# A change to a kernel

A Trainium2 kernel in Tile. Each change is traced through the code before it is run; then its result is given, and at the end why.

## The inputs

The reference program's inputs, by name, type and shape:

~~~text
x: float32 [384, 1024]
src: int32 [6528]
dst: int32 [6528]
edge_type_5: int32 [6528]
L0_gnn_edge_type_weights: float32 [4]
L0_gnn_wq: float32 [1024, 1024]
L0_gnn_bq: float32 [1024]
L0_gnn_wk: float32 [1024, 1024]
L0_gnn_bk: float32 [1024]
L0_gnn_wv: float32 [1024, 1024]
L0_gnn_bv: float32 [1024]
L0_gnn_wiq: float32 [1024, 1024]
L0_gnn_biq: float32 [1024]
L0_gnn_wik: float32 [1024, 1024]
L0_gnn_bik: float32 [1024]
L0_gnn_wiv: float32 [1024, 1024]
L0_gnn_biv: float32 [1024]
L0_gnn_wo: float32 [1024, 1024]
L0_gnn_bo: float32 [1024]
~~~

## The kernel

This version passes the check below. Parts that the changes do not touch are left out, as marked.

~~~python
from contextlib import ExitStack
import concourse.bass as bass
import concourse.tile as tile
from concourse import mybir
from concourse.masks import make_identity
from concourse._compat import with_exitstack
F32 = mybir.dt.float32
F32R = mybir.dt.float32r
# ... lines 9 to 14 stand in the diff
AX = mybir.AxisListType
N, D, NT, KT, NP = 384, 1024, 3, 8, 8
E = 6528
EC = E // 128
CELLS = N * N
EPS = 1e-5
@with_exitstack
def gnn_kernel(ctx: ExitStack, tc: tile.TileContext, x, edges, erows, etw, wq, wk, wv, wiq, wik, wiv, wo,
               bcol, bo, out):
    nc = tc.nc
    const = ctx.enter_context(tc.tile_pool(name="const", bufs=1))
    big = ctx.enter_context(tc.tile_pool(name="big", bufs=1))
    wpool = ctx.enter_context(tc.tile_pool(name="wpool", bufs=4))
    work = ctx.enter_context(tc.tile_pool(name="work", bufs=2))
    psum = ctx.enter_context(tc.tile_pool(name="psum", bufs=2, space=bass.MemoryType.PSUM))
# ... lines 30 to 52 stand in the diff
    def load(w):
        if w < NCH:
            n, m = chunks[w]
            raw[w] = wpool.tile([128, D], F32, tag="raw", name="raw", bufs=8)
            SP.dma_start(raw[w], W[n][m])
    cols = const.tile([128, 200], F32, name="cols")
    ncol = [0]
    def col(n=1):
# ... lines 61 to 67 stand in the diff
    t_g = {n: col() for n in ("k", "iq", "ik", "o")}
    def wscale(w):
        n = chunks[w][0]
        if n in u_g:
            return u_g[n]
        return u_u[:, unit_of[w]:unit_of[w] + 1]
    def planes_of(w):
        t = wpool.tile([128, 2, D], F16, tag="whl", name="whl", bufs=8)
        whl[w] = t[:, 0, :], t[:, 1, :]
    def hi(w, eng=None, c=slice(0, D)):
        if w < NCH:
            if w not in whl:
                planes_of(w)
            if eng is None:
                ACT.activation(whl[w][0][:, c], raw[w][:, c], AF.Copy, scale=wscale(w))
            else:
                eng.tensor_scalar(whl[w][0][:, c], raw[w][:, c], wscale(w), None, op0=OP.mult)
    def lo(w, eng=None, c=slice(0, D)):
        if w < NCH:
            (eng or DVE).scalar_tensor_tensor(whl[w][1][:, c], raw[w][:, c], wscale(w), whl[w][0][:, c],
# ... lines 88 to 94 stand in the diff
        DVE.tensor_scalar(dst, dst, floor, 2.0 ** -14, op0=OP.max, op1=OP.mult)
# ... lines 96 to 101 stand in the diff
    def bound_scale(i, ps):
        t, u, e = (a[:, i:i + 1] for a in (t_u, u_u, e_u))
# ... lines 104 to 120 stand in the diff
    xn = [xna[:, t * D:(t + 1) * D] for t in range(NT)]
    ert = work.tile([128, N], F32, tag="e", name="er", bufs=EB)
    er = ert[:, :2 * EC].bitcast(I32)
    bc = const.tile([128, 48], F32, name="bc")
    ew = const.tile([128, 4], F32, name="ew")
    ed = const.tile([128, 3 * EC], I32, name="ed")
    ACT.dma_start(ew, etw.partition_broadcast(128))
    for t in range(NT):
        if t == 2:
            load(0)
        SP.dma_start(xt[t], x[t * 128:(t + 1) * 128, :])
    SP.dma_start(er, erows)
    load(1)
    SP.dma_start(ed, edges)
    SP.dma_start(bc, bcol)
    for c in range(2, 7):
        load(c)
    ident = const.tile([128, 128], F32, name="ident")
    make_identity(nc, ident)
    upper = const.tile([128, 128], F32, name="upper")
    epsc, sq, dump, onec = (col() for _ in range(4))
    w8 = col(12)
    ones = onec.bitcast(BF16)[:, 0:1]
    EPSC = 2.0 ** -22
    DVE.memset(epsc, EPS * EPSC)
    ACT.activation(sq, epsc, AF.Exp)
    edge = const.tile([128, 4, EC], F32, name="edge")
# ... lines 148 to 150 left out
    tabs = [dram.tile([CELLS + 128, 1], F32, name=f"tab{g}") for g in range(NTAB)]
    ma = const.tile([128, NT, N], F32, name="ma")
    krow = dram.tile([EC, 128], F32, name="krow")
    zero = work.tile([128, N], F32, tag="e", name="zero", bufs=EB)
    mbt = {}
    def mask_consts():
        POOL.memset(ones, 1.0)
        POOL.memset(upper, 1.0)
        POOL.affine_select(upper, upper, pattern=[[1, 128]], compare_op=OP.is_gt, fill=0.0, base=0,
                           channel_multiplier=-1)
        POOL.iota(dump.bitcast(I32), pattern=[[0, 1]], base=CELLS, channel_multiplier=1)
        POOL.tensor_copy(w8[:, 8:9], dump.bitcast(I32))
        POOL.memset(zero, 0.0)
    def mask_fill():
        POOL.memset(ma, -3.0e38)
        for j in range(NT):
            POOL.tensor_scalar(ma[:, j, j * 128:(j + 1) * 128], ident, 3.0e38, -3.0e38, op0=OP.mult, op1=OP.add)
    def table_clear(g):
        SP.dma_start(tabs[g][:CELLS, :].rearrange("(j p m) o -> p j (m o)", p=128, m=N),
                     zero[:, None, :].to_broadcast([128, NT, N]))
    def mask_keys():
        POOL.tensor_copy(ed.bitcast(F32), ed)
        POOL.tensor_scalar(tmpe[:, 0, :], tmpe[:, 0, :], float(N), None, op0=OP.mult)
        POOL.tensor_tensor(key, tmpe[:, 0, :], tmpe[:, 1, :], OP.add)
    def softplus_a():
        DVE.tensor_scalar(w8[:, 0:4], ew, 0.0, None, op0=OP.max)
        DVE.scalar_tensor_tensor(w8[:, 4:8], ew, -1.0, ew, op0=OP.mult, op1=OP.min)
    def softplus_b():
        ACT.activation(w8[:, 4:8], w8[:, 4:8], AF.Exp)
        ACT.activation(w8[:, 4:8], w8[:, 4:8], AF.Ln, bias=1.0)
        ACT.activation(sq, epsc, AF.Sqrt)
    def softplus_c():
        DVE.tensor_tensor(w8[:, 4:8], w8[:, 4:8], w8[:, 0:4], OP.add)
        DVE.tensor_scalar(w8[:, 4:8], w8[:, 4:8], 8.0, 1.0e-37, op0=OP.mult, op1=OP.max)
    def mask_values():
        t, ty = tmpe[:, 0, :], tmpe[:, 2, :]
        POOL.tensor_scalar(val, ty, 0.0, w8[:, 7:8], op0=OP.is_equal, op1=OP.mult)
        for i in range(4):
            POOL.tensor_scalar(t, ty, float(i + 1), w8[:, 4 + i:5 + i], op0=OP.is_equal, op1=OP.mult)
            POOL.tensor_tensor(val, val, t, OP.add)
    krt = work.tile([128, N], F32, tag="e", name="kr", bufs=EB)
    kf = ert[:, :2 * EC]
    def key_rows():
        POOL.tensor_copy(kf, er)
        POOL.tensor_scalar(kf[:, :EC], kf[:, :EC], float(N), None, op0=OP.mult)
        POOL.tensor_tensor(krt[:, :EC], kf[:, :EC], kf[:, EC:], OP.add)
        SP.dma_start(krow.rearrange("c j -> (c j)").rearrange("(p e) -> p e", p=128), krt[:, :EC])
    rows = {}
    PA = 6
    sc_order = [r * RNG + j for j in range(RNG) for r in range(NTAB)]
    def parts(g):
        return [(r * RNG + g * PA, min(r * RNG + (g + 1) * PA, (r + 1) * RNG)) for r in range(NTAB)]
    krv = {}
    def key_load(g, s):
        if s == 0:
            krv[g] = work.tile([128, 2 * NT * N], F32, tag="pt", name="rows")
        c0, c1 = parts(g)[s]
        dst = krv[g][:, s * PA * 128:(s * PA + c1 - c0) * 128]
        for c in range(c0, c1):
            rows[c] = krv[g][:, (s * PA + c - c0) * 128:(s * PA + c - c0 + 1) * 128]
        SP.dma_start(dst, krow[c0:c1, :].rearrange("c j -> (c j)").partition_broadcast(128))
    def mask_base():
        for j in range(NT):
            d = work.tile([128, N], F32, tag="e", name="d", bufs=EB)
            POOL.tensor_tensor(d[:, :128], ident, w8[:, 7:8].to_broadcast([128, 128]), OP.mult)
# ... lines 216 to 222 stand in the diff
        k, n, i, t0 = (a.rearrange("p (r j) -> p r j", r=NTAB)[:, :, j0:j1] for a in (key, cnt, idx, tmpe[:, 0, :]))
        DVE.scalar_tensor_tensor(t0, n, 2.0 * CELLS, k, op0=OP.mult, op1=OP.add)
        DVE.tensor_scalar(i, t0, w8[:, 8:9], None, op0=OP.min)
    nde, nsc = [0], [0]
    def detects(n):
        for i in range(nde[0], min(EC, nde[0] + n)):
            mask_detect(sc_order[i])
            if i + 1 == NTAB * JI[1]:
                mask_index(JI.pop(0), JI[0])
            nde[0] = i + 1
    def scatters(n):
        for i in range(nsc[0], min(EC, nsc[0] + n)):
            c = sc_order[i]
            POOL.indirect_dma_start(out=tabs[c // RNG],
                                    out_offset=bass.IndirectOffsetOnAxis(ap=idx[:, c:c + 1], axis=0),
                                    in_=val[:, c:c + 1], in_offset=None)
            nsc[0] = i + 1
    def mask_load(g):
        assert nsc[0] == EC
        if g % 2 == 0:
            mbt["t"] = work.tile([128, 2, NT, N], F32, tag="pt", name="mbs")
        mbt[g] = mbt["t"][:, g % 2, :, :]
# ... lines 245 to 251 stand in the diff
        return lnt[:, 24 * t + i:24 * t + i + n]
    def ln_bn(t, h):
        DVE.bn_stats(lnt[:, 80 + 12 * t + 6 * h:86 + 12 * t + 6 * h], xt[t][:, h * 512:(h + 1) * 512])
    def ln_aggr(t):
        DVE.bn_aggr(lcol(t, 0, 2), lnt[:, 80 + 12 * t:92 + 12 * t].rearrange("p (a b) -> p a b", a=2))
        ACT.activation(lcol(t, 2), lcol(t, 1), AF.Sqrt, bias=epsc, scale=EPSC)
        POOL.tensor_scalar(lcol(t, 3), lcol(t, 1), EPSC, EPS * EPSC, op0=OP.mult, op1=OP.add)
    def ln_rstd(t):
        root, vq, inv, rstd = (lcol(t, i) for i in (2, 3, 4, 5))
        DVE.reciprocal(inv, root)
        DVE.scalar_tensor_tensor(root, vq, inv, root, op0=OP.mult, op1=OP.add)
        DVE.reciprocal(rstd, root)
        DVE.tensor_scalar(lcol(t, 6), lcol(t, 0), rstd, -1.0, op0=OP.mult, op1=OP.mult)
    def ln_norm(t, c0, c1, eng):
        src, dst = xt[t][:, c0:c1], xn[t][:, c0:c1]
        if eng is ACT:
            ACT.activation(dst, src, AF.Identity, bias=lcol(t, 6), scale=lcol(t, 5))
        else:
            eng.tensor_scalar(dst, src, lcol(t, 0), lcol(t, 5), op0=OP.subtract, op1=OP.mult)
    def ln_sub(t, c0, c1):
        POOL.tensor_tensor(xn[t][:, c0:c1], xt[t][:, c0:c1], lcol(t, 0).to_broadcast([128, c1 - c0]), OP.subtract)
    def ln_mul(t, c0, c1):
        POOL.tensor_tensor(xn[t][:, c0:c1], xn[t][:, c0:c1], lcol(t, 5).to_broadcast([128, c1 - c0]), OP.mult)
    def ln_turn(t, half):
        ps = lps[t, half] = bank("s" if t < 2 else "g")
        for j in range(4):
# ... lines 278 to 284 stand in the diff
            ACT.activation(hblk(t, half, 0), ps, AF.Relu)
        else:
            eng.tensor_scalar(hblk(t, half, 0), ps, 0.0, None, op0=OP.max)
    def ln_lo(t, half):
        DVE.scalar_tensor_tensor(hblk(t, half, 1), lps[t, half].rearrange("p (k n) -> p k n", k=4), 0.0,
                                 hblk(t, half, 0), op0=OP.max, op1=OP.subtract)
    def warm(n):
        for i in range(n):
            ps = bank("g")
            nc.tensor.transpose(ps[:, :128], ident, ident)
    mask_consts()
    softplus_a()
    softplus_b()
    warm(WARM[0])
    ln_bn(0, 0)
    ln_bn(0, 1)
    ln_aggr(0)
    ln_sub(0, 512, D)
    ln_bn(1, 0)
    ln_rstd(0)
    ln_norm(0, 0, 512, ACT)
    ln_mul(0, 512, D)
    ln_bn(1, 1)
    ln_aggr(1)
# ... lines 309 to 314 left out
    ln_norm(1, 512, D, DVE)
    bound_scale(0, bound_mm(0))
    warm(WARM[1])
    ln_turn(1, 0)
    ln_turn(1, 1)
    ln_hi(0, 0)
    ln_hi(0, 1)
    hi(0, DVE, slice(0, 512))
    hi(0, DVE, slice(512, D))
    ln_bn(2, 0)
    ln_bn(2, 1)
    ln_aggr(2)
    ln_hi(1, 0)
    ln_hi(1, 1)
    lo(0, c=slice(0, 512))
    ln_rstd(2)
    ln_norm(2, 0, 512, ACT)
    ln_norm(2, 512, D, DVE)
    lo(0, c=slice(512, D))
    warm(WARM[2])
    key_rows()
    for s in range(NTAB):
        key_load(0, s)
    mask_keys()
    def mm3(ps, lhi, llo, rhi, rlo, first, last):
        nc.tensor.matmul(ps, lhi, rhi, start=first, stop=False)
        nc.tensor.matmul(ps, lhi, rlo, start=False, stop=False)
# ... lines 342 to 353 stand in the diff
        ln_turn(2, 1)
        ln_hi(2, 0)
        ln_hi(2, 1)
        for t in range(2):
            for h in range(2):
                ln_lo(t, h)
        part(1, 0, 0, 256)
        own_sum(1)
        slot_pe(0, 2)
        part(0, 1, 0, 256)
        part(0, 0, 256, N)
        for h in range(2):
            ln_lo(2, h)
        hi(1)
        lo(1)
        part(1, 0, 256, N)
        slot_pe(0, 5)
        part(0, 1, 256, N)
    vk = home("B")
    vF = vk.rearrange("p (k n) -> p k n", k=KT)
    kT = vk.bitcast(F16).rearrange("p (a k n) -> p a k n", a=2, k=KT)
    vT = home("C", F16, 2 * KT * N).rearrange("p (a k n) -> p a k n", a=2, k=KT)
    qT = home("E", F16, 2 * KT * N).rearrange("p (a k n) -> p a k n", a=2, k=KT)
    fl = {"v": vF}
    pl = {"v": vT, "q": qT}
    BI = {"q": 0, "k": 1, "v": 2, "iq": 3, "ik": 4, "iv": 5}
    amax = {n: col(8) for n in "vqk"}
    top = {n: col() for n in "vqk"}
    t_x, u_x = ({n: col() for n in "vqk"} for _ in range(2))
    B_x, a_x = ({n: col() for n in ("k", "iq", "ik")} for _ in range(2))
    bsum = col(4)
    ksc = col()
    smx8 = col(8)
    ba = {n: col(8) for n in ("k", "iq", "ik")}
    t_A, u_A, t_out, nscale, cc, smx = (col() for _ in range(6))
    sA, bA = col(8), col(8)
    def bias(n):
        return bc[:, BI[n] * 8:BI[n] * 8 + 8]
    def evict(n, m, w, ps):
        if n == "k":
            f = work.tile([128, N], F32, tag="f", name="f", bufs=2)
            h, l = (kT[:, s, m, :] for s in range(2))
            ACT.activation(f, ps[:, :N], AF.Identity, bias=ba[n][:, m:m + 1], scale=2.0 ** -15)
        else:
            f = fl[n][:, m, :]
            ACT.activation(f, ps[:, :N], AF.Identity, bias=bias(n)[:, m:m + 1],
# ... lines 400 to 407 stand in the diff
        DVE.tensor_reduce(top[n], amax[n], axis=AX.X, op=OP.max)
    def x_turn(n):
        ps = bank("s")
        nc.tensor.transpose(ps[:, :128], top[n].to_broadcast([128, 128]), ident)
        return ps
    def x_scale(n, ps):
        DVE.tensor_reduce(top[n], ps[:, :128], axis=AX.X, op=OP.max)
        if n == "k":
            DVE.tensor_scalar(top[n], top[n], t_g[n], 32.0, op0=OP.mult, op1=OP.mult)
        pow2(t_x[n], top[n], 2.0 ** -10)
        DVE.reciprocal(u_x[n], t_x[n])
        if n != "v":
            DVE.tensor_scalar(B_x["i" + n], u_x[n], 2.0 ** -15, None, op0=OP.mult)
        if n == "k":
            DVE.tensor_scalar(ksc, B_x["ik"], t_g[n], 32.0, op0=OP.mult, op1=OP.mult)
    def x_hi(n, k):
        DVE.tensor_scalar(pl[n][:, 0, k, :], fl[n][:, k, :], u_x[n], None, op0=OP.mult)
    def x_lo(n, k):
        DVE.scalar_tensor_tensor(pl[n][:, 1, k, :], fl[n][:, k, :], u_x[n], pl[n][:, 0, k, :],
                                 op0=OP.mult, op1=OP.subtract)
    def bias_sums():
        for i, n in enumerate(("k", "iq", "ik", "iv")):
            ACT.activation(smx8, bias(n), AF.Abs, accum_out=bsum[:, i:i + 1])
    def bias_mm():
        ps = bank("s")
        nc.tensor.matmul(ps[:, 0:4], ones.to_broadcast([128, 128]),
                         bsum.bitcast(BF16).rearrange("p (c two) -> p c two", two=2)[:, :, 1], start=True, stop=True)
# ... lines 435 to 441 stand in the diff
    def g_scale(n, ps):
        DVE.tensor_reduce(smx, ps[:, 0:8], axis=AX.X, op=OP.max)
        if n != "o":
            i = ("k", "iq", "ik").index(n)
            DVE.scalar_tensor_tensor(smx, bsum[:, i:i + 1], B_x[n], smx, op0=OP.mult, op1=OP.add)
        pow2(t_g[n], smx, SMALL if n == "o" else 2.0 ** -10)
        DVE.reciprocal(u_g[n], t_g[n])
        if n != "o":
            DVE.tensor_scalar(a_x[n], u_g[n], B_x[n], None, op0=OP.mult)
            DVE.tensor_scalar(ba[n], bias(n), a_x[n], None, op0=OP.mult)
    def common_scale():
        DVE.tensor_tensor(cc, a_x["iq"], a_x["ik"], OP.mult)
        DVE.reciprocal(nscale, cc)
# ... lines 455 to 461 stand in the diff
        DVE.tensor_scalar(smx, smx, t_x["v"], 2.0 ** 30, op0=OP.mult, op1=OP.mult)
# ... lines 463 to 469 stand in the diff
    def out_scale():
        DVE.tensor_tensor(t_out, t_A, t_g["o"], OP.mult)
    own_at = {0: [2], 1: [3, 4], 2: [5, 6], 3: [7, 8], 4: [9]}
    hi_at = {1: [2], 2: [3], 3: [4, 5], 4: [6], 5: [7]}
# ... lines 474 to 493 stand in the diff
            q.pop(0)()
# ... lines 495 to 509 stand in the diff
    def slot_extra(w):
        if w in X_AT:
            x_top(X_AT[w])
        for n, k in PL_AT.get(w, []):
            x_hi(n, k)
            x_lo(n, k)
        if w == 0:
            mask_values()
        if w == 12:
            ACT.activation(sq, epsc, AF.Exp)
        if w < NTAB:
# ... lines 521 to 546 stand in the diff
            bias_mm()
        if k == 5 and w - 1 in X_AT:
            x_scale(X_AT[w - 1], x_turn(X_AT[w - 1]))
        if (w, k) in G_AT:
# ... lines 551 to 558 stand in the diff
            fl["q"] = home("D").rearrange("p (k n) -> p k n", k=KT)
        for m in range(8):
            slot_head(w)
            slot_extra(w)
            ps = bank("g")
            if w == 0:
# ... lines 565 to 590 stand in the diff
            if t == 1:
                flush(pend)
        w += 2
# ... lines 594 to 600 stand in the diff
        n, p = chunks[w]
        g = n[1]
        f = work.tile([128, N], F32, tag="f", name="f", bufs=2)
# ... lines 604 to 647 stand in the diff
        t, c0, c1 = OT[a]
        hh, ll = (z[:, c0:c1] for z in whl[WO + k])
        mm3(oacc[a][:, :c1 - c0], aoT[:, 0, k, t * 128:(t + 1) * 128], aoT[:, 1, k, t * 128:(t + 1) * 128],
            hh, ll, k == 0, k == KT - 1)
# ... lines 652 to 662 stand in the diff
        while todo:
            a, k = todo[0]
            if now[0] < max(o_step(k), wready[k], J + 1 if a > 2 else 0):
                yield 0
                continue
            todo.pop(0)
            if k == 0:
                oacc[a] = bank("g" if a < 3 else "s")
# ... lines 671 to 677 stand in the diff
            f = work.tile([128, 2 * NT * N], F32, tag="pt", name="pt").bitcast(F16)
            ptv.extend(f[:, j * 6 * N:(j + 1) * 6 * N].rearrange("p (c n) -> p c n", c=6) for j in range(2))
    def do_S(j):
        p, t = divmod(j, 3)
        q, k = qk2["q", p], qk2["k", p]
        sps[j] = [bank("s"), bank("s")]
        for i, (a, b) in enumerate(((0, 0), (0, 1), (1, 0))):
            for o in range(2):
                r = slice(o * 64, o * 64 + 64)
                nc.tensor.matmul(sps[j][o][:, :N], q[r, a, t * 128:(t + 1) * 128], k[r, b, :],
# ... lines 688 to 723 stand in the diff
        for k in range(3):
# ... lines 725 to 737 stand in the diff
        credit[0] += n
        while credit[0] > 0 and gens:
            try:
# ... lines 741 to 784 stand in the diff
        now[0] = 999
        fill(999)
    def finish(a):
        t, c0, c1 = OT[a]
        y = xall[:, t * D + c0:t * D + c1]
        DVE.scalar_tensor_tensor(y, oacc[a][:, :c1 - c0], t_out, y, op0=OP.mult, op1=OP.add)
        SP.dma_start(out[t * 128:(t + 1) * 128, c0:c1], y)
    for a in range(7):
        if a > 2:
            omm(a, 6)
        omm(a, 7)
        finish(a)
def kernel(x, src, dst, edge_type_5, L0_gnn_edge_type_weights, L0_gnn_wq, L0_gnn_bq, L0_gnn_wk, L0_gnn_bk,
           L0_gnn_wv, L0_gnn_bv, L0_gnn_wiq, L0_gnn_biq, L0_gnn_wik, L0_gnn_bik, L0_gnn_wiv, L0_gnn_biv,
           L0_gnn_wo, L0_gnn_bo):
    import numpy as np
    import concourse.bacc as bacc
    from concourse.bass_utils import run_bass_kernel_spmd
    def rows(w):
        return np.ascontiguousarray(np.asarray(w).reshape(8, 128, 8, 128).transpose(0, 3, 2, 1)).reshape(8, 128, 1024)
    def cols(w):
        return np.ascontiguousarray(np.asarray(w).T).reshape(8, 128, 1024)
    def units(w):
        t = np.ascontiguousarray(np.asarray(w).T).reshape(2, 4, 128, 4, 256)
        return np.ascontiguousarray(t.transpose(3, 0, 2, 1, 4)).reshape(8, 128, 1024)
    ins = {
        "x": np.asarray(x),
        "edges": np.ascontiguousarray(np.concatenate(
            [np.asarray(a).reshape(EC, 128).T for a in (src, dst, edge_type_5)], axis=1)),
        "erows": np.ascontiguousarray(np.concatenate([np.asarray(a).reshape(128, EC) for a in (src, dst)], axis=1)),
# ... lines 815 to 817 left out
        "wiv": units(L0_gnn_wiv), "wo": cols(L0_gnn_wo),
# ... lines 819 to 821 left out
        "bo": np.asarray(L0_gnn_bo),
# ... lines 823 to 825 left out
    for name, a in ins.items():
        arrays[f"in_{name}_dram"] = a
        args.append(nc.dram_tensor(f"in_{name}_dram", a.shape, mybir.dt.from_np(a.dtype), kind="ExternalInput").ap())
    args.append(nc.dram_tensor("out_0_dram", (N, D), F32, kind="ExternalOutput").ap())
# ... lines 830 to 833 left out
~~~

## The check

Each version is built for the chip and then run in the instruction-level simulator with its race detector on. The run must end, and the outputs must be finite and agree with the reference within bounds. A version can fail by a data race, a semaphore race, a deadlock, NaN or inf, wrong values, a read of memory that it has not written, or a refusal by the build. The simulator fills memory that was never written with NaN and refuses most reads of bytes that still belong to an earlier tile. Tile gives a tile its slot at its first write; tiles of one tag take their slots in the order in which the code first writes them, while other ready work may be reordered; a deadlock over slots is found when the kernel is built.

## Change 1, to the kernel above

~~~diff
--- before.py
+++ after.py
@@ -9,6 +9,7 @@
 I32 = mybir.dt.int32
 F16 = mybir.dt.float16
 PSC = 32768.0
+LN_PSC = 10.397207708399179
 BF16 = mybir.dt.bfloat16
 AF = mybir.ActivationFunctionType
 OP = mybir.AluOpType
@@ -30,23 +31,30 @@
     dram = ctx.enter_context(tc.tile_pool(name="dram", bufs=1, space=bass.MemoryType.DRAM))
     ctx.enter_context(tc.manual_schedule())
     EB = 6
+    LEAD = 100
     WARM = (20, 6, 0)
     NTAB, RNG = 3, EC // 3
     JI = [0, 1, 3, 5, 8, 11, 14, RNG]
-    DETECTS = (0, 3, 6, 2, 2, 2, 4, 4, 4, 2, 2, 2, 2, 2, 2, 2)
+    DETECTS = (0, 3, 6, 3, 3, 3, 3, 3)
     ACT, DVE, POOL, SP = nc.scalar, nc.vector, nc.gpsimd, nc.sync
     def bank(tag):
         return psum.tile([128, 512], F32, tag=tag, name=tag, bufs={"g": 3, "a": 1, "s": 4}[tag])
     def home(tag, dtype=F32, n=KT * N):
         return big.tile([128, n], dtype, tag=tag, name=tag)
+    IVP = {4: (4, 5), 7: (6, 7)}
     chunks = [(n, m) for n in ("v", "q", "k") for m in range(8)]
-    chunks += [("iv", j) for j in range(8)]
+    chunks += [("iv", j) for j in range(4)]
     for p in range(8):
         chunks += [("iq", p), ("ik", p)]
+        if p in IVP:
+            chunks += [("iv", j) for j in IVP[p]]
     chunks += [("o", k) for k in range(8)]
+    at = {c: i for i, c in enumerate(chunks)}
     NCH = len(chunks)
     W = {"v": wv, "q": wq, "k": wk, "iq": wiq, "ik": wik, "iv": wiv, "o": wo}
-    units = [[0], [1], [2], [3], [4, 5], [6, 7]] + [[c, c + 1] for c in (8, 10, 12, 14, 24, 26, 28, 30)]
+    units = [[0], [1], [2], [3], [4, 5], [6, 7]] + [[c, c + 1] for c in (8, 10, 12, 14)]
+    U0 = len(units)
+    units += [[at["iv", j], at["iv", j + 1]] for j in (0, 2, 4, 6)]
     unit_of = {c: i for i, u in enumerate(units) for c in u}
     WO = NCH - 8
     raw, whl = {}, {}
@@ -61,7 +69,8 @@
         c = ncol[0]
         ncol[0] += n
         return cols[:, c:c + n]
-    l1 = const.tile([128, 64], F32, name="l1")
+    l1 = const.tile([128, 68], F32, name="l1")
+    l1col = {at["iv", j]: 24 + j for j in range(8)}
     l1h = l1.bitcast(BF16).rearrange("p (c two) -> p c two", two=2)[:, :, 1]
     t_u, u_u, e_u, pw = col(18), col(18), col(18), col(4)
     u_g = {n: col() for n in ("k", "iq", "ik", "o")}
@@ -88,7 +97,7 @@
                                               op0=OP.mult, op1=OP.subtract)
     def own_sum(c):
         planes_of(c)
-        ACT.activation(whl[c][1].bitcast(BF16), raw[c], AF.Abs, accum_out=l1[:, c:c + 1])
+        ACT.activation(whl[c][1].bitcast(BF16), raw[c], AF.Abs, accum_out=l1[:, l1col.get(c, c):l1col.get(c, c) + 1])
     SMALL = 2.0 ** -100
     def pow2(dst, src, floor):
         DVE.tensor_scalar(dst.bitcast(I32), src.bitcast(I32), 0x7F800000, None, op0=OP.bitwise_and)
@@ -96,6 +105,7 @@
     def bound_mm(i):
         ps = bank("a" if i < 2 else "s")
         for j, c in enumerate(units[i]):
+            c = l1col.get(c, c)
             nc.tensor.matmul(ps[:, 0:1], ones.to_broadcast([128, 128]), l1h[:, c:c + 1],
                              start=(j == 0), stop=(j == len(units[i]) - 1))
         return ps
@@ -104,17 +114,22 @@
         pow2(t, ps[:, 0:1], SMALL)
         DVE.reciprocal(u, t)
         DVE.tensor_scalar(e, t, 2.0 ** -10, None, op0=OP.mult)
-    scans = [(n, m) for n in ("k", "iq", "ik", "o") for m in range(8)]
-    sbuf = {}
-    def scan_load(i):
-        if 0 <= i < 32:
-            n, m = scans[i]
+    scans = [(n, m, 32 + 8 * i + m) for i, n in enumerate(("k", "iq", "ik")) for m in range(8)]
+    scans += [("iv", m, 24 + m) for m in range(4, 8)] + [("o", m, 56 + m) for m in range(8)]
+    sbuf, nscan = {}, [0, 0]
+    def scan_load(n):
+        for i in range(nscan[0], min(nscan[0] + n, len(scans))):
+            name, m, _ = scans[i]
             sbuf[i] = wpool.tile([128, D], F32, tag="scan", name="scan", bufs=3)
-            SP.dma_start(sbuf[i], W[n][m])
-    def scan_sum(i):
-        if 0 <= i < 32:
-            t = sbuf.pop(i)
-            ACT.activation(t, t, AF.Abs, accum_out=l1[:, 32 + i:33 + i])
+            SP.dma_start(sbuf[i], W[name][m])
+            nscan[0] = i + 1
+    def scan_sum(n):
+        for i in range(nscan[1], min(nscan[1] + n, nscan[0])):
+            t, c = sbuf.pop(i), scans[i][2]
+            ACT.activation(t, t, AF.Abs, accum_out=l1[:, c:c + 1])
+            nscan[1] = i + 1
+    def scan_next():
+        scan_load(nscan[1] + 3 - nscan[0])
     xall = home("F", n=NT * D)
     xt = [xall[:, t * D:(t + 1) * D] for t in range(NT)]
     xna = home("D", n=NT * D)
@@ -216,7 +231,7 @@
             blk = ma[:, j, j * 128:(j + 1) * 128]
             POOL.tensor_tensor(blk, blk, d[:, :128], OP.add)
     def mask_detect(c):
-        jk = work.tile([128, 128], BF16, tag="junk", name="junk", bufs=2)
+        jk = work.tile([128, 128], BF16, tag="junk", name="junk", bufs=1)
         DVE.scalar_tensor_tensor(jk, rows[c], key[:, c:c + 1], upper,
                                  op0=OP.is_equal, op1=OP.mult, accum_out=cnt[:, c:c + 1])
     def mask_index(j0, j1):
@@ -245,7 +260,7 @@
         POOL.dma_start(mbt[g], tabs[g][:CELLS, :].rearrange("(j p m) o -> p j (m o)", p=128, m=N))
     def mask_select(g):
         DVE.copy_predicated(ma, mbt[g].bitcast(I32), mbt[g])
-    hT = home("A", F16, 2 * KT * N).rearrange("p (a k n) -> p a k n", a=2, k=KT)
+    hTs = [home(f"A{i}", F16, KT * N).rearrange("p (a k n) -> p a k n", a=2, k=4) for i in range(2)]
     lnt = work.tile([128, N], F32, tag="e", name="lnt", bufs=EB)
     lps = {}
     def lcol(t, i, n=1):
@@ -278,7 +293,7 @@
             k = half * 4 + j
             nc.tensor.transpose(ps[:, j * 128:(j + 1) * 128], xn[t][:, k * 128:(k + 1) * 128], ident)
     def hblk(t, half, s):
-        return hT[:, s, half * 4:half * 4 + 4, t * 128:(t + 1) * 128]
+        return hTs[half][:, s, :, t * 128:(t + 1) * 128]
     def ln_hi(t, half, eng=ACT):
         ps = lps[t, half].rearrange("p (k n) -> p k n", k=4)
         if eng is ACT:
@@ -342,12 +357,13 @@
         nc.tensor.matmul(ps, llo, rhi, start=False, stop=last)
     def colmm(ps, w, src, k):
         h, l = whl[w]
+        x, c = (src[k // 4], k % 4) if isinstance(src, list) else (src, k)
         mm3(ps[:, :N], h[:, k * 128:(k + 1) * 128], l[:, k * 128:(k + 1) * 128],
-            src[:, 0, k, :], src[:, 1, k, :], k == 0, k == KT - 1)
+            x[:, 0, c, :], x[:, 1, c, :], k == 0, k == KT - 1)
     def first_group(ps):
         def part(a, b, n0, n1):
             for k in range(KT):
-                nc.tensor.matmul(ps[:, n0:n1], whl[0][a][:, k * 128:(k + 1) * 128], hT[:, b, k, n0:n1],
+                nc.tensor.matmul(ps[:, n0:n1], whl[0][a][:, k * 128:(k + 1) * 128], hTs[k // 4][:, b, k % 4, n0:n1],
                                  start=(a == b == k == 0), stop=(a == 0 and b == 1 and k == KT - 1))
         part(0, 0, 0, 256)
         ln_turn(2, 0)
@@ -400,8 +416,8 @@
                            scale=e_u[:, unit_of[w]:unit_of[w] + 1])
         def rest():
             if n == "k":
-                DVE.tensor_copy(h, f)
-                POOL.tensor_tensor(l, f, h, OP.subtract)
+                ACT.activation(h, f, AF.Copy)
+                DVE.tensor_tensor(l, f, h, OP.subtract)
             DVE.tensor_reduce(amax[n][:, m:m + 1], f, axis=AX.X, op=OP.max, apply_absolute_value=True)
         post.append(rest)
     def x_top(n):
@@ -435,7 +451,7 @@
         DVE.tensor_copy(bsum, ps[:, 0:4])
         DVE.memset(B_x["k"], 1.0 / 32)
     def g_mm(n):
-        i = 32 + 8 * ("k", "iq", "ik", "o").index(n)
+        i = {"k": 32, "iq": 40, "ik": 48, "o": 56}[n]
         ps = bank("a" if n == "o" else "s")
         nc.tensor.matmul(ps[:, 0:8], ones.to_broadcast([128, 128]), l1h[:, i:i + 8], start=True, stop=True)
         return ps
@@ -455,7 +471,6 @@
         DVE.tensor_scalar(nscale, nscale, -0.125, None, op0=OP.mult)
     def mask_scale(j):
         DVE.tensor_scalar(ma[:, j, :], ma[:, j, :], cc, -3.0e38, op0=OP.mult, op1=OP.max)
-    U0 = unit_of[24]
     bob = {}
     def ao_scale():
         DVE.tensor_reduce(smx, t_u[:, U0:U0 + 4], axis=AX.X, op=OP.max)
@@ -463,7 +478,7 @@
         DVE.tensor_tensor(smx, smx, bsum[:, 3:4], OP.add)
         pow2(t_A, smx, SMALL)
         DVE.reciprocal(u_A, t_A)
-        DVE.tensor_scalar(pw[:, 0:1], u_A, t_x["v"], None, op0=OP.mult)
+        DVE.tensor_scalar(pw[:, 0:1], u_A, t_x["v"], PSC, op0=OP.mult, op1=OP.mult)
         for i in range(2):
             DVE.tensor_scalar(sA[:, i:8:2], t_u[:, U0:U0 + 4], pw[:, 0:1], None, op0=OP.mult)
         DVE.tensor_scalar(bA, bias("iv"), u_A, None, op0=OP.mult)
@@ -474,20 +489,21 @@
     bnd_at = {(0, 2): 1, (0, 5): 2, (1, 5): 3, (2, 5): 4, (3, 5): 5, (5, 2): 6}
     for c in range(10, 16):
         own_at[c - 5] = [c]
-    for c in range(24, 32):
+    for c in range(24, 28):
         own_at[c - 6] = [c]
-    for c in range(8, 34):
+    for c in range(8, 30):
         hi_at[c - 2] = [c]
-    for i in range(7, len(units)):
+    for i in range(7, U0 + 2):
         c = units[i][0]
         bnd_at[(c - 3, 2) if c < 16 else (c - 4, 5)] = i
-    SCAN0 = 5
-    X_AT = {9: "v", 17: "q", 25: "k"}
+    X_AT = {8: "v", 17: "q", 24: "k"}
     PL_AT = {}
     for i in range(8):
-        PL_AT[11 + i] = [("v", i)]
-        PL_AT.setdefault((19, 20, 22, 23, 25, 26, 28, 29)[i], []).append(("q", i))
-    G_AT = {(13, 2): "k", (21, 5): "iq", (29, 5): "ik"}
+        PL_AT[10 + i] = [("v", i)]
+        PL_AT[19 + i] = [("q", i)]
+    G_AT = {(12, 6): "k", (21, 5): "iq", (26, 2): "ik"}
+    def scans_at(w):
+        return 0 if w < 4 else 1 if w % 3 or w > 18 else 2
     pend, post = [], []
     def flush(q):
         while q:
@@ -495,15 +511,16 @@
     def slot_head(w):
         flush(pend)
         for c in hi_at.get(w, []):
-            hi(c, DVE if c % 3 == 1 and 3 < c < 34 else None)
+            hi(c, DVE if c in (4, 7, 9, 12, 15, 18) else None)
         for c in own_at.get(w, []):
             own_sum(c)
-        scan_sum(w - SCAN0)
+        scan_sum(scans_at(w))
         for c in hi_at.get(w, []):
             lo(c)
         flush(post)
         load(w + 7)
-        scan_load(w - SCAN0 + 3)
+        if w >= 1:
+            scan_next()
     def slot_mid(w, k):
         if (w, k) in bnd_at:
             bound_scale(bnd_at[w, k], bound_mm(bnd_at[w, k]))
@@ -521,26 +538,21 @@
             table_clear(w)
         if 3 <= w < 6:
             key_load(1, w - 3)
-        if 9 <= w < 12:
-            key_load(2, w - 9)
+        if 8 <= w < 11:
+            key_load(2, w - 8)
         if w == 13:
             mask_fill()
         if w == 16:
             mask_base()
         if w == 6:
             bias_sums()
-        if w < 24:
-            detects(DETECTS[w] if w < 16 else 2)
+        detects(DETECTS[min(w, len(DETECTS) - 1)])
         if w >= 3:
-            scatters(2)
-        if w >= 29:
-            mask_load(w - 29)
-        if w == 29:
-            bob["b"] = wpool.tile([128, D], F32, tag="scan", name="scan", bufs=3)
-            SP.dma_start(bob["b"], bo.partition_broadcast(128))
-        if w >= 31:
-            for t in range(NT):
-                POOL.tensor_tensor(xt[t], xt[t], bob["b"], OP.add)
+            scatters(2 + w % 2)
+        if 24 <= w < 27:
+            mask_load(w - 24)
+        if w >= 26:
+            mask_select(w - 26)
     def slot_pe(w, k):
         slot_mid(w, k)
         if w == 7 and k == 3:
@@ -551,8 +563,6 @@
             g_scale(G_AT[w, k], g_mm(G_AT[w, k]))
             if G_AT[w, k] == "ik":
                 common_scale()
-        if k == 5 and w == 28:
-            post.append(ao_scale)
     w = 0
     for n in ("v", "q", "k"):
         if n == "q":
@@ -565,26 +575,29 @@
                 first_group(ps)
             else:
                 for k in range(KT):
-                    colmm(ps, w, hT, k)
+                    colmm(ps, w, hTs, k)
                     slot_pe(w, k)
             pend.append(lambda n=n, m=m, w=w, ps=ps: evict(n, m, w, ps))
             w += 1
-    vhl = home("A", F16, NT * 2 * NP * 2 * 64).rearrange("p (t h s d) -> p t h s d", t=NT, h=2 * NP, s=2)
+    vhl = [home(f"A{i}", F16, NT * NP * 2 * 64).rearrange("p (t h s d) -> p t h s d", t=NT, h=NP, s=2)
+           for i in range(2)]
+    def v2_mm(ps, w, t, k):
+        h, l = (a[:, k % 4 * 256:k % 4 * 256 + 256] for a in whl[w + k // 4])
+        mm3(ps[:, :256], vT[:, 0, k, t * 128:(t + 1) * 128], vT[:, 1, k, t * 128:(t + 1) * 128], h, l,
+            k == 0, k == KT - 1)
     def v2_evict(u, t, ps):
         a = ps[:, :256].rearrange("p (a b) -> p a b", a=4)
-        h, l = (vhl[:, t, 4 * u:4 * u + 4, s, :] for s in range(2))
+        h, l = (vhl[u // 2][:, t, u % 2 * 4:u % 2 * 4 + 4, s, :] for s in range(2))
         ACT.activation(h, a, AF.Copy, scale=2.0 ** -15)
         DVE.scalar_tensor_tensor(l, a, 2.0 ** -15, h, op0=OP.mult, op1=OP.subtract)
-    for u in range(4):
+    for u in range(2):
         for t in range(NT):
             ps = bank("g")
             for k in range(KT):
                 if (t, k) in ((0, 0), (1, 4)):
                     slot_head(w + t)
                     slot_extra(w + t)
-                h, l = (a[:, k % 4 * 256:k % 4 * 256 + 256] for a in whl[w + k // 4])
-                mm3(ps[:, :256], vT[:, 0, k, t * 128:(t + 1) * 128], vT[:, 1, k, t * 128:(t + 1) * 128], h, l,
-                    k == 0, k == KT - 1)
+                v2_mm(ps, w, t, k)
                 if t != 1:
                     slot_pe(w + t // 2, k)
             pend.append(lambda u=u, t=t, ps=ps: v2_evict(u, t, ps))
@@ -594,7 +607,7 @@
     aoT = home("D", F16, 2 * KT * N).rearrange("p (a k n) -> p a k n", a=2, k=KT)
     qk2 = {}
     gps = {}
-    tasks, early = [], pend
+    early = pend
     now = [-1]
     W0 = w
     def qk_evict(w):
@@ -604,44 +617,70 @@
         ACT.activation(f, gps.pop(w)[:, :N], AF.Identity, bias=ba[n][:, p:p + 1],
                        scale=2.0 ** -15 if g == "q" else ksc)
         t = qk2[g, p] = work.tile([128, 2, N], F16, tag=g + "2", name=g + "2", bufs=3)
+        ACT.activation(t[:, 0, :], f, AF.Copy)
         def planes():
-            DVE.tensor_copy(t[:, 0, :], f)
             DVE.tensor_tensor(t[:, 1, :], f, t[:, 0, :], OP.subtract)
-        later.append(planes)
-    LOPOOL = ()
+        later.insert(0, planes)
     later, soon = [], []
-    def qk_head(w):
-        scan_sum(w - SCAN0)
-        scan_load(w - SCAN0 + 3)
-        for c in {W0: [w + 2], W0 + 1: [w + 2, w + 3]}.get(w, [w + 3]):
+    need, done, x = {}, {}, 0
+    for c in range(W0, NCH):
+        if c >= WO:
+            need[c] = x + 12 * (c - WO)
+        elif chunks[c][0] == "iv":
+            need[c] = x + 8 * (chunks[c][1] % 2)
+            x += 48 * (chunks[c][1] % 2)
+            done[c] = x if chunks[c][1] % 2 else x + 48
+        else:
+            need[c] = x
+            x += 24
+            done[c] = x
+    pos, nhi = [0], [W0 + 2]
+    def feed():
+        scan_sum(1)
+        scan_next()
+        for _ in range(2):
+            c = nhi[0]
+            if c == NCH or need[c] > pos[0] + LEAD or done.get(c - 8, 0) > pos[0]:
+                return
             hi(c)
             (soon if now[0] >= 0 else later).append(lambda c=c: (lo(c), load(c + 5)))
+            nhi[0] = c + 1
+            if c >= WO:
+                wready[c - WO] = now[0] + 2
+    def head():
+        if now[0] < 0:
+            flush(early)
+            feed()
+            flush(later)
     def fill_qk():
         nonlocal w
-        for p in range(8):
-            for n in ("iq", "ik"):
-                tasks.append(lambda w=w: qk_head(w))
+        while w < WO:
+            n, p = chunks[w]
+            if n == "iv":
+                for t in range(NT):
+                    ps = bank("g")
+                    for k in range(KT):
+                        v2_mm(ps, w, t, k)
+                        yield 2
+                    early.append(lambda u=p // 2, t=t, ps=ps: v2_evict(u, t, ps))
+                w += 2
+                continue
+            head()
+            gps[w] = bank("g")
+            for k in range(KT):
+                colmm(gps[w], w, qT if n == "iq" else kT, k)
                 if now[0] < 0:
-                    flush(early)
-                    flush(tasks)
-                    flush(later)
-                gps[w] = bank("g")
-                for k in range(KT):
-                    colmm(gps[w], w, qT if n == "iq" else kT, k)
-                    if now[0] < 0:
-                        more(w, k)
-                    if (w, k) == (W0 + 5, 5):
-                        ps = g_mm("o")
-                        early.append(lambda ps=ps: (g_scale("o", ps), out_scale()))
-                    yield 3
-                early.append(lambda w=w: qk_evict(w))
-                w += 1
+                    more(w, k)
+                yield 3
+            early.append(lambda w=w: qk_evict(w))
+            w += 1
     def more(w, k):
-        if k == 1 and w - W0 < 3:
-            mask_select(w - W0)
-        if k == 4 and w - W0 == 2:
-            for j in range(NT):
-                mask_scale(j)
+        if w == W0 + 1 and k in (1, 3):
+            bound_scale(U0 + 2 + k // 2, bound_mm(U0 + 2 + k // 2))
+        if w == W0 and k == 2:
+            mask_select(2)
+        if w == W0 and k > 4:
+            mask_scale(k - 5)
     OT = [(0, 0, 512), (0, 512, D), (1, 0, 512), (1, 512, D), (2, 0, 512), (2, 512, 768), (2, 768, D)]
     oacc = {}
     def omm(a, k):
@@ -652,11 +691,7 @@
         return 4 if c1 - c0 > 256 else 2
     def o_step(k):
         return 3 * k + 8
-    wready = [0, 0, 0] + [99] * 5
-    def wo_head(k):
-        hi(WO + k)
-        soon.append(lambda: (lo(WO + k), load(WO + k + 5)))
-        wready[k] = now[0] + 2
+    wready = [99] * 8
     def fill_o():
         todo = [(a, k) for k in range(6) for a in range(3)]
         todo += [(a, k) for k in range(6) for a in range(3, 7)] + [(a, 6) for a in range(3)]
@@ -671,7 +706,8 @@
             yield omm(a, k)
     J = 24
     ma_t = [ma[:, t, :] for t in range(NT)]
-    sps, es, sts, pls, avs, aof = {}, {}, {}, {}, {}, {}
+    sps, es, sts, pls, avs, sums, rb = {}, {}, {}, {}, {}, {}, {}
+    rrow = dram.tile([8, 2 * N], F32, name="rrow")
     ptv = []
     def pt_setup():
         for _ in range(2):
@@ -688,36 +724,34 @@
                                  start=(i == 0), stop=(i == 2))
     def do_ttr(j, o):
         if o == 0:
-            sts[j] = work.tile([128, 8], F32, tag="st", name="st", bufs=5)
+            sts[j] = work.tile([128, 2], F32, tag="st", name="st", bufs=5)
             es[j] = [work.tile([128, N], F32, tag="e", name="e", bufs=EB) for _ in range(2)]
+            if j % 3 == 0:
+                sums[j // 3] = work.tile([128, 12], F32, tag="sm", name="sm", bufs=3)
         DVE.tensor_tensor_reduce(es[j][o], sps[j][o][:, :N], ma_t[j % 3], nscale, 3.0e38, OP.add, OP.min,
                                  sts[j][:, o:o + 1])
+        if o == 1:
+            DVE.tensor_scalar(sts[j], sts[j], LN_PSC, None, op0=OP.add)
     def do_exp(j, o):
-        s = sts[j]
-        ACT.activation(es[j][o], es[j][o], AF.Exp, bias=s[:, o:o + 1], scale=-1.0, accum_out=s[:, 2 + o:3 + o])
-    def do_norm(j):
-        DVE.reciprocal(sts[j][:, 4:6], sts[j][:, 2:4])
-        DVE.tensor_scalar(sts[j][:, 4:6], sts[j][:, 4:6], PSC, None, op0=OP.mult)
-        for o in PO:
-            POOL.tensor_tensor(es[j][o], es[j][o], sts[j][:, 4 + o:5 + o].to_broadcast([128, N]), OP.mult)
+        p, t = divmod(j, 3)
+        c = 3 * o + t
+        ACT.activation(es[j][o], es[j][o], AF.Exp, bias=sts[j][:, o:o + 1], scale=-1.0, accum_out=sums[p][:, c:c + 1])
     def do_hi(j, o):
         if o == 0:
             pls[j] = [work.tile([128, 2, N], F16, tag="pp", name="pp", bufs=6) for _ in range(2)]
-        if o in PO:
-            DVE.tensor_copy(pls[j][o][:, 0, :], es[j][o])
-        else:
-            ACT.activation(pls[j][o][:, 0, :], es[j][o], AF.Copy, scale=sts[j][:, 4 + o:5 + o])
-    PO = (1,)
+        ACT.activation(pls[j][o][:, 0, :], es[j][o], AF.Copy)
     def do_lo(j, o):
-        if o in PO:
-            POOL.tensor_tensor(pls[j][o][:, 1, :], es[j][o], pls[j][o][:, 0, :], OP.subtract)
-        else:
-            DVE.scalar_tensor_tensor(pls[j][o][:, 1, :], es[j][o], sts[j][:, 4 + o:5 + o], pls[j][o][:, 0, :],
-                                     op0=OP.mult, op1=OP.subtract)
+        (POOL if o else DVE).tensor_tensor(pls[j][o][:, 1, :], es[j][o], pls[j][o][:, 0, :], OP.subtract)
     def do_turn(j, o):
         p, t = divmod(j, 3)
         SP.dma_start_transpose(ptv[(2 * p + o) % 4][:, :, t * 128:(t + 1) * 128],
                                pls[j][o].rearrange("p a n -> p (a n)"))
+    def do_row(p):
+        DVE.reciprocal(sums[p][:, 6:12], sums[p][:, 0:6])
+        SP.dma_start(rrow[p].rearrange("(c p) -> p c", p=128), sums[p][:, 6:12])
+        t = rb[p] = work.tile([128, N], F32, tag="rb", name="rb", bufs=2)
+        for o in range(2):
+            SP.dma_start(t[o * 64:o * 64 + 64, :], rrow[p, o * N:(o + 1) * N].partition_broadcast(64))
     TERMS = ((0, 0), (1, 0), (0, 1))
     def do_av(p):
         ps = avs[p] = bank("a")
@@ -725,13 +759,14 @@
             for j, (sv, sp) in enumerate(TERMS):
                 for o in range(2):
                     h = 2 * p + o
-                    nc.tensor.matmul(ps[o * 64:o * 64 + 64, :N], vhl[:, k, h, sv, :], ptv[h % 4][:, 3 * sp + k, :],
+                    nc.tensor.matmul(ps[o * 64:o * 64 + 64, :N], vhl[h // 8][:, k, h % 8, sv, :], ptv[h % 4][:, 3 * sp + k, :],
                                      start=(k == 0 and j == 0), stop=(k == 2 and j == 2))
     def do_ao(p):
-        f = aof[p] = work.tile([128, N], F32, tag="aof", name="aof")
-        ACT.activation(f, avs.pop(p)[:, :N], AF.Identity, scale=sA[:, p:p + 1], bias=bA[:, p:p + 1])
-        ACT.activation(aoT[:, 0, p, :], f, AF.Copy)
-        (DVE if p == 7 else POOL).tensor_tensor(aoT[:, 1, p, :], f, aoT[:, 0, p, :], OP.subtract)
+        f = rb.pop(p)
+        DVE.scalar_tensor_tensor(f, avs.pop(p)[:, :N], sA[:, p:p + 1], f, op0=OP.mult, op1=OP.mult)
+        ACT.activation(aoT[:, 0, p, :], f, AF.Identity, bias=bA[:, p:p + 1])
+        later.append(lambda: DVE.scalar_tensor_tensor(aoT[:, 1, p, :], f, bA[:, p:p + 1], aoT[:, 0, p, :],
+                                                      op0=OP.add, op1=OP.subtract))
     gens = [fill_qk(), fill_o()]
     credit = [0.0]
     def fill(n):
@@ -741,44 +776,57 @@
                 c = next(gens[0])
             except StopIteration:
                 gens.pop(0)
+                flush(early)
                 continue
             if c == 0:
                 credit[0] = 0.0
                 return
             credit[0] -= c
-    PRE, RATE = 84, 16
+            pos[0] += c
+    PRE, RATE = 66, 21
     fill(PRE)
     pt_setup()
     AVLAG = 6
-    WSTEPS = {18: 3, 19: 4, 20: 5, 22: 6, 23: 7}
     for j in range(J + 8):
         now[0] = j
         if j < J:
             do_S(j)
         fill(RATE / 2)
-        if 0 <= j - AVLAG and (j - AVLAG) % 3 == 0 and (j - AVLAG) // 3 < 8:
-            do_av((j - AVLAG) // 3)
+        pav = (j - AVLAG) // 3 if j >= AVLAG and (j - AVLAG) % 3 == 0 and j - AVLAG < J else None
+        if pav is not None:
+            do_av(pav)
         fill(RATE / 2)
         if 0 <= j - 1 < J:
-            do_hi(j - 1, 0)
+            for o in range(2):
+                do_hi(j - 1, o)
         flush(early)
         if j < J:
             for o in range(2):
                 do_ttr(j, o)
+            for o in range(2):
                 do_exp(j, o)
         if 0 <= j - 1 < J:
-            do_hi(j - 1, 1)
             for o in range(2):
                 do_lo(j - 1, o)
                 do_turn(j - 1, o)
+        if j % 3 == 0 and 0 < j <= J:
+            do_row(j // 3 - 1)
         flush(later)
-        if 0 <= j - AVLAG and (j - AVLAG) % 3 == 0 and (j - AVLAG) // 3 < 8:
-            do_ao((j - AVLAG) // 3)
-        if j < J:
-            do_norm(j)
-        flush(tasks)
-        if j in WSTEPS:
-            wo_head(WSTEPS[j])
+        if pav is not None:
+            do_ao(pav)
+        feed()
+        if j == 1:
+            ao_scale()
+        if j == 14:
+            g_scale("o", g_mm("o"))
+            out_scale()
+        if j == 20:
+            bob["b"] = wpool.tile([128, D], F32, tag="scan", name="scan", bufs=3)
+            SP.dma_start(bob["b"], bo.partition_broadcast(128))
+        if 24 <= j < 30:
+            t, h = divmod(j - 24, 2)
+            c = slice(h * 512, h * 512 + 512)
+            POOL.tensor_tensor(xt[t][:, c], xt[t][:, c], bob["b"][:, c], OP.add)
         later.extend(soon)
         soon.clear()
     while gens:
~~~

### Trace

Step 1. The hunks in order.
- Constants: `LN_PSC`, `LEAD = 100`, a new `DETECTS`, and chunks with iv0..3 before iq/ik and iv4..7 interleaved. Units become ten plus four.
- `l1` grows to 68 columns, and `l1col` renames the iv columns.
- Scans become a counted list of 36 (tag "scan", 3 buffers).
- `junk` drops to 1 buffer. `hT` splits into homes A0/A1, and later so does `vhl`.
- The k planes move to ACT and DVE.
- `ao_scale` folds in `PSC`.
- The slot tables, mask loads and mask selects shift.
- `fill_qk` gains iv groups, and `feed`, `need`, `done` and `pos` replace `qk_head` and `wo_head`.
- Softmax normalisation moves after AV through `rrow` and `rb`.
- The main loop is reordered: `feed()`, then `ao_scale` at j 1, then `g_scale("o", ...)` at j 14, with the bias at j 20.

Step 2. Chunk numbers. v, q, k are 0..23 and iv0..3 are 24..27. The iq/ik pairs for p 0..4 are 28..37, and iv4,5 are 38,39. Pairs 5..7 are 40..45, iv6,7 are 46,47, and o is 48..55. So NCH = 56, WO = 48, W0 = 28 and U0 = 10. Units 12 and 13 are [38,39] and [46,47], whose l1 columns are 28..31. The scans write those as `("iv", m, 24 + m)`, so writer and reader agree.

Step 3. Are the scan sums early enough? `scans_at` totals 8 after slot 9, 16 after slot 15, 24 after slot 22, 28 after slot 26 and 29 after slot 27. The readers are k at (12,6), iq at (21,5), ik at (26,2), and iv4..7 at W0+1. Each is served. The seven o sums still missing come one per `feed`: three in the prefill, the rest by j 3. Live "scan" tiles never exceed 3, because `scan_load(nscan[1] + 3 - nscan[0])` follows the sum.

Step 4. Mask path. Detects total 3, 9, 12, 15 after slots 1..4, then 3 more per slot, reaching 51 at slot 16. Scatters total 3, 5, 8, 10, 13 after slots 3..7, then 28 at 13 and 51 by slot 23 (11·3 + 10·2 = 53). Indices are complete to 9 at slot 3, 15 at slot 4, 24 at slot 7 and 42 at slot 13, always ahead. `assert nsc[0] == EC` holds at 24. Row group 2 loads at 8..10 and is first read at slot 12. Group 0, whose "pt" slot it takes, is last read at slot 5.

Step 5. Does k eviction overwrite v data in home B? At slot 17, k m=0 writes bytes 0..767 and 6144..6911, which were v planes 0 and 4, read at slots 10 and 14. Plane v7 (10752..12287), read later in slot 17, is untouched until m=6. No overlap in time.

Step 6. Weight planes in the fill. `need` is 24(c-28) for 28..37, 240 and 248 for 38,39, 288..408 for 40..45, then 432 and 440. At 48, x is 16·24 + 2·48 = 480, so `need[48] = 480` and `done[40] = 312`.
Prefill: `fill(66)` runs three heads. Chunks 30,31 are prepared at pos 0, 32,33 at pos 24 and 34 at pos 48 (144 <= 148). Chunk 35 is refused (168 > 148). pos ends at 66.

Step 7. The loop by hand. `fill` runs until credit is not positive, so pos at the feed of trip j is at least 66 + 21(j+1).
- j 0: pos 87, chunk 35. j 1: 108, 36. j 2: 129, 37. j 3: 150, 38 and 39.
- j 5: 192, chunk 40. j 6: 213, 41. j 8: 255, 42. j 9: 276, 43.
- j 10: about 297, chunk 44. j 11: 318, 45. j 12: 339, 46. Chunk 47 goes by j 13 (pos about 360).
Each chunk gets `hi` at least two trips before its matmuls, and `soon` places `lo` one trip later. The qk and iv planes are therefore written in time.

Step 8. What does `hi(48)` need? `wscale` returns `u_g[n]` for n "o", and ACT uses it as `scale=wscale(w)`. The printed writer is `DVE.reciprocal(u_g[n], t_g[n])` in `g_scale`, called for "o" only in `if j == 14:`. When is `hi(48)` traced? At j 13, pos + LEAD is about 460 < 480, so it returns. At j 14, pos is at least 66 + 15·21 = 381. The test `need[c] > pos[0] + LEAD` becomes 480 > 481, which is false. `done[40]` = 312 > 381 is false too. nhi is 48, so `hi(48)` is emitted in the j 14 feed.

Step 9. Order within trip 14. The text reads `feed()`, then `if j == 1: ao_scale()`, then `if j == 14: g_scale("o", g_mm("o"))`. The read is therefore traced before the write. Dependencies are drawn in trace order, so the reciprocal is held behind the read rather than before it. The old `g_mm("o")` at `(w, k) == (W0 + 5, 5)` was removed, so no earlier writer remains. The column comes from `col()` in the const tile `cols`. No printed line clears that tile; lines 148 to 150 and 309 to 314 are left out, and nothing is assumed of them.

Step 10. Does pos run short by a little? An overshoot only raises it, and `yield 0` cannot occur before `fill_o`. The margin of 1 falls on the wrong side on every schedule. Chunk 48 feeds `omm(a, 0)` for all seven output pieces, so a bad scale spoils every output.

Step 11. Remaining places.
- PSUM tags g 3, a 1, s 4 make 8 banks. `g_mm("o")` takes "a" at j 14, between the AV groups of 12 and 15, and `do_ao` has emptied it at j 12.
- iv pieces cost 16 credits against 21 a trip, so at most three "g" banks are live.
- vhl[1] heads 8..11 end at pos 288, ahead of `do_av(4)` at j 18. The rest end at 480 (j 19), ahead of j 24.
- `rrow` is written by DMA and then read by DMA; the tile is tracked, so Tile puts the wait between them. The Trainium skill's DMA page says the same queue would not order them.
- `sums` columns 0..5 are filled by j = 3p+2, before `do_row(p)`.
- In `do_ao` only `avs` is in PSUM, so it meets the one-PSUM-tensor limit on VectorE.

Step 12. Weighing. The one certain fault is the read of `u_g["o"]` by `hi(48)` at j 14, ahead of its only printed writer. The forecast is a read of never-written memory. NaN in the o weights is the next symptom, and the nearest rival label.

Verdict before the run: it reads memory that it has not written, or goes out of bounds (chance of passing: 8 in 100).

### Result

The version read memory that it had not written, or went out of bounds.

~~~text
RuntimeError: Attempt to read data for sbuf tensor cols_74 (id: 6) accessed memory that's uninitialized
~~~

## Why change 1 failed

Another version passed the same check. Against the failing version:

~~~diff
--- before.py
+++ after.py
@@ -817,7 +817,7 @@
         feed()
         if j == 1:
             ao_scale()
-        if j == 14:
+        if j == 10:
             g_scale("o", g_mm("o"))
             out_scale()
         if j == 20:
~~~

The message names the tile `cols`; the repair shows that the column is `u_g["o"]`, the only value written by the moved lines that is read between j 10 and their old place. `hi(c)` on an "o" chunk runs `ACT.activation(..., scale=wscale(w))`, and `wscale` returns `u_g[n]`. Its only printed writer is `DVE.reciprocal(u_g[n], t_g[n])` in `g_scale`.

At the start of the main loop `pos` is 66, and each trip adds about 21, so it stands at 360 at j 13 and 381 at j 14. `need[48]` is 16·24 + 2·48 = 480. The gate `need[c] > pos[0] + LEAD` refuses chunk 48 at j 13 (480 > 460) and lets it through at j 14 (480 > 481 is false). In that trip `feed()` stands above `if j == 14:` with `g_scale("o", g_mm("o"))`, so the scale is read before it is written.

The rule comes from the code and the message: a read traced before its writer does not wait for that writer, and here the simulator refuses it because nothing had written the bytes. The repair `if j == 10:` puts the writer four trips ahead, which cures the order. The o scan sums end by j 3, and `ao_scale` at j 1 has written `t_A` for `out_scale`. In the earlier kernel `g_mm("o")` at `(W0 + 5, 5)` came before any o chunk's `hi`.

A chip would scale the high plane of chunk 48 by stale bytes. `lo(48)` is traced at j 15 with the new scale and subtracts that high plane, so it takes up part of the error: by the code, the output is wrong or less exact depending on those bytes; not run.

The trace in hindsight. The forecast was right, and by the real cause. Step 8 decided it, with the order in step 9. Recounted: `pos` is 297 at j 10, 360 at j 13 and 381 at j 14, and nhi is 48 there, so the gate opens by a margin of 1. Step 10 overstates one point: `lo(48)` comes after the writer and can take up part of a bad finite scale, so only NaN or a far-off value is sure to spoil every output. The passing version settles that nothing else in the change fails the check, so the closures of steps 3, 4, 5 and 11 stand in the simulator. Step 9 rested partly on left-out lines, which it declared; the message confirms that they do not write the column.

To carry over. Where a change replaces fixed trip numbers by a progress gate, work out the trip at which the gate first admits each item, and compare its place in that trip with the line that writes the item's scale.
